# A change to a kernel

A Trainium2 kernel in raw Bass. Each change is traced through the code before it is run; then its result is given, and at the end why.

## The inputs

From the reference program:

~~~python
kernel_name = 'mk_flamingo_gated_d2_seqx_r2_3e72f8'
~~~

The reference program's inputs, by name, type and shape:

~~~text
x: float32 [2, 2048, 512]
ctx_1024: float32 [2, 154, 512]
mask_BxSxS2_ik0: int32 [2, 2048, 154]
g_xattn: float32 [2]
g_ffn: float32 [2]
L0_xattn_wq_w: float32 [512, 512]
L0_xattn_wk_w: float32 [512, 512]
L0_xattn_wv_w: float32 [512, 512]
L0_xattn_dense_w: float32 [512, 512]
L0_xattn_wq_b: float32 [512]
L0_xattn_wk_b: float32 [512]
L0_xattn_wv_b: float32 [512]
L0_xattn_dense_b: float32 [512]
L0_ffn_W1: float32 [512, 2048]
L0_ffn_b1: float32 [2048]
L0_ffn_W2: float32 [2048, 512]
L0_ffn_b2: float32 [512]
L1_xattn_Wq: float32 [512, 512]
L1_xattn_bq: float32 [512]
L1_xattn_Wk: float32 [512, 512]
L1_xattn_bk: float32 [512]
L1_xattn_Wv: float32 [512, 512]
L1_xattn_bv: float32 [512]
L1_xattn_qn_scale: float32 [512]
L1_xattn_qn_bias: float32 [512]
L1_xattn_kn_scale: float32 [512]
L1_xattn_kn_bias: float32 [512]
L1_xattn_vn_scale: float32 [512]
L1_xattn_vn_bias: float32 [512]
L1_xattn_Wo: float32 [512, 512]
L1_xattn_bo: float32 [512]
L1_ffn_w1: float32 [512, 2048]
L1_ffn_b1: float32 [2048]
L1_ffn_w2: float32 [2048, 512]
L1_ffn_b2: float32 [512]
~~~

## The kernel

This version passes the check below. Parts that the changes do not touch are left out, as marked.

~~~python
import concourse.bass as bass
from concourse import mybir
from concourse.alu_op_type import AluOpType as ALU
from contextlib import ExitStack
from dataclasses import dataclass
import math
import numpy as np
DT = mybir.dt
F32, F32R, BF16, F16, I32 = DT.float32, DT.float32r, DT.bfloat16, DT.float16, DT.int32
ACT = mybir.ActivationFunctionType
AX = mybir.AxisListType
B, S, D = 2, 2048, 512
KEYS, HEADS, DH = 154, 16, 32
INNER = 2048
P = 128
KT = D // P
MT = INNER // P
GH = P // DH
CHUNK = 512
QT = CHUNK // P
CPB = S // CHUNK
NCH = B * CPB
TAIL = KEYS - P
SLOT = 32
KPAD = P + SLOT
BIG = float(2.0 ** 100)
LN_EPS, HEAD_LN_EPS = 1e-5, 1e-6
ROUND_256 = float(1.5 * 2 ** 15)
ROUND_4 = float(1.5 * 2 ** 21)
HALF_STEP = 0.125
ROUND_IN = ROUND_256 + HALF_STEP
TO_GRID = ROUND_4 - ROUND_IN - HALF_STEP
ONES_COL = 31
T2, T8 = 2048, 8192
EARLY = 8 * T2
BD_AT = 17 * T2
MASKS = BD_AT + 19712
SMALL = MASKS + 3712
KEYS_AT = 29 * T2
MIDDLE = 42 * T2
LATE = 67 * T2
LAST = 95 * T2
ODD = 103 * T2
def hi_lo_matmul(nc, out, lhs, rhs, first, last):
    passes = ((0, 0), (0, 1), (1, 0))
    for n, (a, b) in enumerate(passes):
        done = nc.tensor.matmul(out, lhs[a], rhs[b], start=first and n == 0,
                                stop=last and n == len(passes) - 1)
    return done
# ... lines 50 to 58 left out
class Named:
    def __init__(self, nc, ctx, prefix):
        self.nc, self.ctx, self.prefix, self.sems = nc, ctx, prefix, []
        ctx.callback(self.end)
    def end(self):
        self.nc.clear_and_free_semaphores(self.sems)
        self.nc.all_engine_barrier()
    def sb(self, name, shape, dt=F32):
        return self.ctx.enter_context(self.nc.sbuf_tensor(f"{self.prefix}_{name}", shape, dt))
    def ps(self, name, shape, dt=F32):
        return self.ctx.enter_context(self.nc.psum_tensor(f"{self.prefix}_{name}", shape, dt))
    def sem(self, name):
        self.sems.append(self.nc.alloc_semaphore(f"{self.prefix}_{name}"))
        return self.sems[-1]
class Place:
    def __init__(self, nc, prefix):
        self.nc, self.prefix = nc, prefix
    def at(self, name, offset, shape, dt=F32):
        with ExitStack() as skip:
            if offset:
                skip.enter_context(self.nc.sbuf_tensor(f"{self.prefix}_{name}_skip", [P, offset // 4], F32))
            return skip.enter_context(self.nc.sbuf_tensor(f"{self.prefix}_{name}", shape, dt))
    def small(self, offset, group):
        room = [offset]
        def place(name, shape):
            tensor = self.at(f"{group}_{name}", room[0], shape)
            room[0] += -(-4 * math.prod(shape[1:]) // 32) * 32
            assert room[0] <= KEYS_AT
            return tensor
        return place
# ... lines 89 to 94 left out
        def _(sp):
            sp.dma_start(ident[:, :], ident_dram).then_inc(loaded, 16)
            sp.dma_start(gates[:, :], gates_dram).then_inc(loaded, 16)
        @block.scalar
        def _(act):
            act.wait_ge(loaded, 32)
            nc.scalar.activation(gates[:, :], gates[:, :], ACT.Tanh).then_inc(cast, 1)
            nc.scalar.activation(ident_bf[:, :], ident[:, :], ACT.Copy).then_inc(cast, 1)
class Front:
    def __init__(self, nc, ctx, pre, w, given):
        n, place = Named(nc, ctx, pre + "front"), Place(nc, pre + "front")
        self.nc, self.given = nc, given
        self.src = dict(ctx0=w["ctxT"][0], ctx1=w["ctxT"][1], wk=w["wk"], wv=w["wv"], wq=w["wq"], wd=w["wd"])
        base = dict(ctx=MIDDLE + 13 * T2, wk=KEYS_AT, wv=LAST, wq=0, wd=LAST)
        self.hi, self.lo, self.raw = ({x: place.at(f"{x}_{y}", o + T8 * i, [P, KT * D], dt)
                                       for x, o in base.items()}
                                      for i, y, dt in ((0, "hi", F32R), (1, "lo", F32R), (1, "raw", F32)))
        half = KT * D // 2
        self.parts = dict(ctx0=[(0, half)], ctx1=[(half, 2 * half)], wk=[(0, half), (half, 2 * half)],
                          wv=[(0, 2 * half)], wq=[(0, 2 * half)], wd=[(0, 2 * half)])
        self.order = ("wq", "wk", "ctx0", "ctx1", "wv", "wd") if given else \
            ("ctx0", "wk", "ctx1", "wv", "wq", "wd")
        self.loaded = {x: n.sem(f"{x}_in") for x in self.order}
        self.s_hi, self.s_lo = n.sem("s_hi"), n.sem("s_lo")
        self.stored = n.sem("stored")
    def pair(self, name):
        return self.hi[name], self.lo[name]
    def after(self, name, half=-1):
        ahead = sum(len(self.parts[x]) for x in self.order[:self.order.index(name)])
        return ahead + (len(self.parts[name]) if half < 0 else half + 1)
    def load(self, sp, name):
        (a, _), (_, b) = self.parts[name][0], self.parts[name][-1]
        sp.dma_start(self.raw[name.rstrip("01")][:, a:b].rearrange("p (k c) -> p k c", k=KT),
                     self.src[name].rearrange("(k p) c -> p k c", p=P)).then_inc(self.loaded[name], 16)
    def round_hi(self, act, name):
        x = name.rstrip("01")
        act.wait_ge(self.loaded[name], 16)
        for a, b in self.parts[name]:
            self.nc.scalar.activation(self.hi[x][:, a:b], self.raw[x][:, a:b], ACT.Copy).then_inc(self.s_hi, 1)
    def take_lo(self, dve, name):
        x = name.rstrip("01")
        for i, (a, b) in enumerate(self.parts[name]):
            dve.wait_ge(self.s_hi, self.after(name, i))
            self.nc.vector.tensor_tensor(self.lo[x][:, a:b], self.raw[x][:, a:b],
                                         self.hi[x][:, a:b].bitcast(F32), ALU.subtract).then_inc(self.s_lo, 1)
def layer_phase(nc, pre, w, ident, ident_bf, gate, gate_f, norm, place, x_in, front, ahead, src,
                mid, dst):
    with ExitStack() as ctx:
        n = Named(nc, ctx, pre + "lay")
        at = place.at
        keys = Keys(at("k_hi", KEYS_AT, [P, B, KT, KPAD], F32R),
# ... lines 146 to 150 left out
                    at("v_tail", KEYS_AT + 22528, [P, B, KT, P]))
        ctx_v, wk_s, wv_s, wq, wd = (front.pair(x) for x in ("ctx", "wk", "wv", "wq", "wd"))
        ctx_v = [x[:, :].rearrange("p (b k c) -> p b k c", b=B, k=KT) for x in ctx_v]
        k_nat = at("k_nat", MIDDLE + 21 * T2, [P, 2 * B, D])
# ... lines 155 to 181 left out
        RB = 2
# ... lines 183 to 188 left out
        LAG, HB, AB = 3, 4, 3
# ... lines 190 to 220 left out
        bank = [n.ps(f"bank{i}", [P, 512]) for i in range(2)]
# ... lines 222 to 224 left out
        hid, tr = bank, [values, sums]
        s_lo = front.s_lo
        k_rows_in, v_rows_in, v_norm_in = n.sem("k_rows_in"), n.sem("v_rows_in"), n.sem("v_norm_in")
        kv_zeroed, kv_ps, kv_bias = n.sem("kv_zeroed"), n.sem("kv_ps"), n.sem("kv_bias")
# ... lines 229 to 249 left out
        sT_ps, recip_done, widened, rT_ps, c_normed = (n.sem(s) for s in (
            "sT_ps", "recip_done", "widened", "rT_ps", "c_normed"))
        cT_hi, cT_lo = n.sem("cT_hi"), n.sem("cT_lo")
        y_ps, y_done, xg_done, stored = (n.sem(s) for s in ("y_ps", "y_done", "xg_done", "stored"))
        WB = 4
# ... lines 255 to 264 left out
        NS = HEADS + KT
        NM = KT * QT
        last = NCH - 1
        given = front.given
        made = 1 if given else 0
        PIECES = GH + 1
# ... lines 271 to 282 left out
        def _(sp):
            def load(i):
                if i:
                    sp.wait_ge(xT_ps, KT * i)
                if i == last and given:
                    sp.wait_ge(front.stored, 16)
                if i == NCH + 1:
                    sp.wait_ge(stored, 16 * NCH)
# ... lines 291 to 294 left out
            def load_masks(it):
                if it:
                    sp.wait_ge(mask_done, it)
                sp.dma_start(mask_in[:, :, :], w["mask"][it].rearrange("q p k -> p q k"))\
                    .then_inc(mask_loaded, 16)
            def load_maskT(it, i):
                if it < NCH:
                    g = PIECES * it + i
                    if g >= 2:
                        sp.wait_ge(maskT_done, g - 1)
                    sp.dma_start(maskT_in[:, g % 2, :], w["maskT"][it, i]).then_inc(maskT_in_sem[g % 2], 16)
            def load_residual(i):
                if i:
                    sp.wait_ge(stored, 16 * (i if i != NCH else last))
                else:
                    sp.wait_ge(v_placed, GH * B)
                sp.dma_start(xg[:, :, :], src_v[i] if i < NCH else mid_v[i - NCH]).then_inc(xg_loaded, 16)
            def load_last_residual():
                sp.wait_ge(xT_ps, KT * (NCH + 1))
                sp.dma_start(x_in[:, :, :], src_v[last]).then_inc(last_loaded, 16)
            def store(i):
                if i < NCH:
                    sp.wait_ge(y_done, QT * i + QT)
                    sp.dma_start(mid_v[i], (x_in if i == last else xg)[:, :, :]).then_inc(stored, 16)
                else:
                    sp.wait_ge(yf_done, QT * (i - NCH) + QT)
                    final = ahead is not None and i == 2 * NCH - 1
                    sp.dma_start(dst_v[i - NCH], xg[:, :, :]).then_inc(ahead.stored if final else stored, 16)
# ... lines 323 to 336 left out
            if not given:
                front.load(sp, "ctx0")
                front.load(sp, "wk")
                front.load(sp, "ctx1")
                load(0)
            sp.dma_start(kv_rows[:, 0, :], w["bk_rows"]).then_inc(k_rows_in, 16)
            front.load(sp, "wv")
            if not given:
                front.load(sp, "wq")
            sp.dma_start(kv_rows[:, 1, :], w["bv_rows"]).then_inc(v_rows_in, 16)
            if norm:
# ... lines 348 to 367 left out
            sp.wait_ge(kv_ps, 8)
            front.load(sp, "wd")
            if norm:
                load_masks(1)
# ... lines 372 to 439 left out
            def rstd_of(it, mv_done, eps_done, done, m, r, e):
                pool.wait_ge(mv_done, QT * it + QT)
                nc.gpsimd.tensor_tensor(r[:, :], m[:, :, 1], e, ALU.add).then_inc(eps_done, 1)
                pool.wait_ge(eps_done, it + 1)
                nc.gpsimd.tensor_tensor(r[:, :], r[:, :], minus_half[:, :], ALU.pow)\
                    .then_inc(done, 1)
            def x_rstd_of(it):
                rstd_of(it - made, x_mv, x_eps, x_rstd, mv, rstd, eps[:, 0:QT])
            def q_rstd_of(it):
                rstd_of(it, q_agg, q_eps, q_rs, q_mv, q_rstd, eps[:, QT:2 * QT])
# ... lines 450 to 467 left out
            def weights_lo(m):
                for i in range(2):
                    pool.wait_ge(w_hi, 2 * m + i + 1)
                    nc.gpsimd.tensor_tensor(tw_lo[m][:, i, :], tw_raw[m][:, i, :],
                                            tw_hi[m][:, i, :].bitcast(F32), ALU.subtract)\
                        .then_inc(w_lo, 1)
            def kv_rstd_of(u):
                pool.wait_ge(kv_agg, u + 1)
                nc.gpsimd.tensor_scalar(kv_rstd[:, u:u + 1], kv_mv[:, u, 1:2], HEAD_LN_EPS, None,
                                        ALU.add).then_inc(kv_eps, 1)
                pool.wait_ge(kv_eps, u + 1)
                nc.gpsimd.tensor_tensor(kv_rstd[:, u:u + 1], kv_rstd[:, u:u + 1], minus_half[:, 0:1],
                                        ALU.pow).then_inc(kv_rs, 1)
# ... lines 481 to 526 left out
        def _(act):
            def pick_front():
                act.wait_ge(consts_in, n_consts)
                for k in range(2):
                    nc.scalar.activation(pick[:, k * KT:(k + 1) * KT, :],
                                         pick_raw[:, k * KT:(k + 1) * KT, :], ACT.Copy)\
                        .then_inc(pick_done, 1)
# ... lines 534 to 546 left out
            def k_hi_of(b):
                act.wait_ge(k_out, KT * b + KT)
                nc.scalar.activation(keys.hi[:, b, :, :], k_all[:, b, :, :], ACT.Copy).then_inc(k_hi, 1)
            def k_bd_of(b, js):
                act.wait_ge(kv_zeroed, 4)
                act.wait_ge(k_out, KT * b + KT)
                for j in js:
                    nc.scalar.activation(keys.bd[own_rows[j], b, :, j, :], k_all[own_rows[j], b, :, 0:KEYS],
                                         ACT.Copy).then_inc(bd_done, 1)
                    nc.scalar.activation(keys.tail_hi[own_rows[j], b, :, j, :],
                                         k_all[own_rows[j], b, :, P:KPAD], ACT.Copy).then_inc(bd_done, 1)
# ... lines 558 to 574 left out
            def q_front(it, ts):
                for t in ts:
                    act.wait_ge(q_ps, KT * it + t + 1)
                    nc.scalar.activation(qT_of(it)[0][:, t, :], bank[t % 2][:, :], ACT.Identity,
                                         bias=q_col[:, 1, t:t + 1]).then_inc(q_hi, 1)
            def q_front_norm(it, ts):
                for t in ts:
                    act.wait_ge(qT_ps, KT * it + t + 1)
                    nc.scalar.activation(q_raw[:, t, :], bank[t % 2][:, :], ACT.Identity,
                                         scale=q_col[:, 0, t:t + 1], bias=q_col[:, 1, t:t + 1])\
                        .then_inc(q_filled, 1)
                    act.wait_ge(q_filled, KT * it + t + 1)
                    nc.scalar.activation(qT1[0][:, t, :], q_raw[:, t, :], ACT.Copy)\
                        .then_inc(q_hi, 1)
            def neg_front(it):
                act.wait_ge(neg_ps, it + 1)
                nc.scalar.activation(negT[:, :], sums[:, :], ACT.Copy, scale=-1.0)\
                    .then_inc(neg_done, 1)
            def exps_tail(it):
                for t in range(KT):
                    act.wait_ge(score_ps, NS * it + t + 1)
                    if it:
                        act.wait_ge(p_used, KT * (it - 1) + t + 1)
                    nc.scalar.activation(p_tail[:, t, :], score[:, t, :], ACT.Exp).then_inc(exp_done, 1)
            def exps_main(it, t):
                if KT * it + t >= 2:
                    act.wait_ge(p_used, KT * it + t - 1)
                for j in range(GH):
                    act.wait_ge(score_ps, NS * it + KT + GH * t + j + 1)
                    nc.scalar.activation(p_main[:, t % 2, j, :], score[:, j, :], ACT.Exp)\
                        .then_inc(exp_done, 1)
            def c_evict(it, t):
                act.wait_ge(c_ps, KT * it + t + 1)
                if it >= 2:
                    act.wait_ge(cT_lo, KT * (it - 2) + t + 1)
                nc.scalar.activation(c_sb[:, it % 2, t, :], values[:, :], ACT.Copy).then_inc(c_out, 1)
            def s_evict(it):
                act.wait_ge(p_used, KT * it + KT)
                if it:
                    act.wait_ge(sT_ps, it)
                else:
                    act.wait_ge(k_lo, (GH + 1) * B)
                nc.scalar.activation(s_sb[:, :], sums[:, :], ACT.Copy).then_inc(s_out, 1)
            def cT_back(it, ts):
                for t in ts:
                    act.wait_ge(c_normed, KT * it + t + 1)
                    nc.scalar.activation(cT[0][:, t, :], c_sb[:, it % 2, t, :], ACT.Copy)\
                        .then_inc(cT_hi, 1)
            def weights_hi(m):
                for i, ready in enumerate((w1_in, w2_in)):
                    act.wait_ge(ready[m % WB], 16 * (m // WB + 1))
                    nc.scalar.activation(tw_hi[m][:, i, :], tw_raw[m][:, i, :], ACT.Copy)\
                        .then_inc(w_hi, 1)
            def relu_hi(u):
                act.wait_ge(h_ps, u + 1)
                if u >= 2:
                    act.wait_ge(h_lo, u - 1)
                nc.scalar.activation(full[u % 2][:, :], hid[u % 2][:, :], ACT.Relu,
                                     bias=b1[:, u % MT:u % MT + 1]).then_inc(h_full, 1)
                act.wait_ge(h_full, u + 1)
                if u >= HB:
                    act.wait_ge(h_used, u - HB + 1)
                nc.scalar.activation(h[0][u % HB][:, :], full[u % 2][:, :], ACT.Copy)\
                    .then_inc(h_hi, 1)
            def gelu_ends(u):
                act.wait_ge(h_full, u + 1)
                if u >= 2:
                    act.wait_ge(dist, u - 1)
                nc.scalar.activation(grid[u % 2][:, :], full[u % 2][:, :], ACT.Identity,
                                     bias=grid_bias[:, 2:3]).then_inc(gridded, 1)
                act.wait_ge(gridded, u + 1)
                if u >= 2:
                    act.wait_ge(added, u - 1)
                if u >= AB:
                    act.wait_ge(h_lo, u - AB + 1)
                nc.scalar.activation(at_grid[u % AB][:, :], grid[u % 2][:, :], ACT.Gelu,
                                     bias=grid_bias[:, 0:1]).then_inc(ends, 1)
                nc.scalar.activation(at_next[u % 2][:, :], grid[u % 2][:, :], ACT.Gelu,
                                     bias=grid_bias[:, 1:2]).then_inc(ends, 1)
            def rounded_hi(u):
                act.wait_ge(added, u + 1)
                nc.scalar.activation(at_grid[u % AB][:, :], at_grid[u % AB][:, :], ACT.Identity,
                                     bias=grid_bias[:, 3:4]).then_inc(rounded, 1)
                act.wait_ge(rounded, u + 1)
                if u >= HB:
                    act.wait_ge(h_used, u - HB + 1)
                nc.scalar.activation(h[0][u % HB][:, :], at_grid[u % AB][:, :], ACT.Identity,
                                     bias=grid_bias[:, 4:5]).then_inc(h_hi, 1)
            if given:
                xT_front(0, range(KT))
            for name in (("wv",) if given else ("ctx0", "wk", "ctx1", "wv", "wq")):
                front.round_hi(act, name)
            if not given:
                xT_front(0, range(KT))
            pick_front()
            if not norm:
                q_front(0, (0, 1))
            k_out_of(0)
            k_out_of(1)
            k_bd_of(0, (0, 1))
            if not norm:
                q_front(0, (2,))
            k_bd_of(0, (2, 3))
            if not norm:
                q_front(0, (3,))
            k_hi_of(0)
            if norm:
                act.wait_ge(zeroed, n_zero)
                q_front_norm(0, range(KT))
            k_hi_of(1)
            k_bd_of(1, range(GH))
            act.wait_ge(pick_done, 2)
            for it in range(NCH):
                more = it < last
                xT_front(it + 1, (0, 1))
                neg_front(it)
                xT_front(it + 1, (2, 3))
                exps_tail(it)
                if it < B:
                    v_tail_of(it)
                if not norm:
                    if more:
                        q_front(it + 1, (0,))
                    else:
                        relu_hi(0)
                exps_main(it, 0)
                if not norm:
                    if more:
                        q_front(it + 1, (1,))
                    else:
                        relu_hi(1)
                exps_main(it, 1)
                c_evict(it, 0)
                if more and not norm:
                    q_front(it + 1, (2, 3))
                exps_main(it, 2)
                c_evict(it, 1)
                exps_main(it, 3)
                if it:
                    cT_back(it - 1, (0, 1))
                else:
                    front.round_hi(act, "wd")
                if more and norm:
                    q_front_norm(it + 1, (0, 1))
                c_evict(it, 2)
                if it:
                    cT_back(it - 1, (2, 3))
                c_evict(it, 3)
                if more and norm:
                    q_front_norm(it + 1, (2, 3))
                s_evict(it)
                if it == last - 1:
                    weights_hi(0)
                    weights_hi(1)
            if norm:
                gelu_ends(0)
                gelu_ends(1)
            weights_hi(2)
            weights_hi(3)
            if norm:
                rounded_hi(0)
                rounded_hi(1)
            cT_back(last, range(KT))
            for m in range(2, MT):
                for mm in ((4, 5, 6) if m == 2 else (m + 4,)):
                    if mm < MT:
                        weights_hi(mm)
                if m == MT - 1:
                    xT_front(NCH + 1, (0, 1))
                if norm:
                    gelu_ends(m)
                else:
                    relu_hi(m)
                if m == MT - 1:
                    xT_front(NCH + 1, (2, 3))
                if norm and m > 2:
                    rounded_hi(m - 1)
            for f in range(1, NCH):
                for m in range(MT):
                    u = MT * f + m
                    turn = m == MT - 1 and f < last
                    if turn:
                        xT_front(NCH + f + 1, (0, 1))
                    if norm:
                        gelu_ends(u)
                    else:
                        relu_hi(u)
                    if turn:
                        xT_front(NCH + f + 1, (2, 3))
                    if norm:
                        rounded_hi(u - 1)
                    if ahead and f == last and m in (8, 10, 15):
                        for name in {8: ("wq",), 10: ("wk",), 15: ("ctx0", "ctx1")}[m]:
                            ahead.round_hi(act, name)
            if norm:
                rounded_hi(MT * NCH - 1)
                for q in range(QT):
                    act.wait_ge(y_bias, QT * last + q + 1)
                    nc.scalar.activation(y_at[:, q, :], y_at[:, q, :], ACT.Identity,
                                         bias=grid_bias[:, 3:4]).then_inc(y_up, 1)
                    act.wait_ge(y_up, q + 1)
                    nc.scalar.activation(y_at[:, q, :], y_at[:, q, :], ACT.Identity,
                                         bias=grid_bias[:, 4:5]).then_inc(y_round, 1)
        @block.vector
        def _(dve):
            def norm_stats(it):
                dve.wait_ge(x_loaded, 16 * (it - made) + 16)
                for q in range(QT):
                    nc.vector.bn_stats(stats[:, q, :], x_in[:, q, :]).then_inc(x_stats, 1)
                dve.wait_ge(x_stats, QT * (it - made) + QT)
                nc.vector.memset(hold[:, :], 0.0)
                for q in range(QT):
                    nc.vector.bn_aggr(mv[:, q, :], stats[:, q, :]).then_inc(x_mv, 1)
            def norm_apply(it):
                dve.wait_ge(x_rstd, it - made + 1)
                for q in range(QT):
                    nc.vector.tensor_scalar(x_in[:, q, :], x_in[:, q, :], mv[:, q, 0:1],
                                            rstd[:, q:q + 1], ALU.subtract, ALU.mult)\
                        .then_inc(x_norm, 1)
            def mask_front(it):
                dve.wait_ge(mask_loaded, 16 * it + 16)
                if it:
                    dve.wait_ge(max_ps, NM * it)
                nc.vector.tensor_scalar(mask_add[:, :, :], mask_in[:, :, :], 0, -BIG,
                                        ALU.is_equal, ALU.mult).then_inc(mask_done, 1)
            def maskT_front(it, i):
                g = PIECES * it + i
                dve.wait_ge(maskT_in_sem[g % 2], 16 * (g // 2) + 16)
                if it:
                    dve.wait_ge(score_ps, NS * it if i else NS * (it - 1) + KT)
                nc.vector.tensor_scalar(mask_main[:, i - 1, :] if i else mask_tail[:, :],
                                        maskT_in[:, g % 2, :], 0, -BIG, ALU.is_equal,
                                        ALU.mult).then_inc(maskT_done, 1)
            def xT_front(i, ks=range(KT)):
                to, ps = (xT if i < NCH else xTf), (bank if i <= NCH else tr)
                for k in ks:
                    dve.wait_ge(xT_hi, KT * i + k + 1)
                    nc.vector.tensor_tensor(to[1][:, k, :], ps[k % 2][:, :],
                                            to[0][:, k, :].bitcast(F32), ALU.subtract)\
                        .then_inc(xT_lo, 1)
            def q_front(it, ts):
                for t in ts:
                    hi, lo = qT_of(it)
                    dve.wait_ge(q_hi, KT * it + t + 1)
                    nc.vector.scalar_tensor_tensor(lo[:, t, :], bank[t % 2][:, :],
                                                   q_col[:, 1, t:t + 1],
                                                   hi[:, t, :].bitcast(F32), ALU.add,
                                                   ALU.subtract).then_inc(q_lo, 1)
            def q_rows_front(it, qs):
                for q in qs:
                    dve.wait_ge(q_ps, QT * it + q + 1)
                    nc.vector.tensor_tensor(qn[:, q, :], bank[q % 2][:, :], q_rows[:, :], ALU.add)\
                        .then_inc(q_row, 1)
                    dve.wait_ge(q_row, QT * it + q + 1)
                    nc.vector.bn_stats(q_stats[:, q, :], qn[:, q, :]).then_inc(q_st, 1)
            def q_norm_stats(it):
                dve.wait_ge(q_st, QT * it + QT)
                nc.vector.memset(hold[:, :], 0.0)
                for q in range(QT):
                    nc.vector.bn_aggr(q_mv[:, q, :], q_stats[:, q, :]).then_inc(q_agg, 1)
            def q_norm_apply(it):
                dve.wait_ge(q_rs, it + 1)
                for q in range(QT):
                    nc.vector.tensor_scalar(qn[:, q, :], qn[:, q, :], q_mv[:, q, 0:1],
                                            q_rstd[:, q:q + 1], ALU.subtract, ALU.mult)\
                        .then_inc(q_norm, 1)
            def qT_front(it, ts):
                for t in ts:
                    dve.wait_ge(q_hi, KT * it + t + 1)
                    nc.vector.tensor_tensor(qT1[1][:, t, :], q_raw[:, t, :],
                                            qT1[0][:, t, :].bitcast(F32), ALU.subtract)\
                        .then_inc(q_lo, 1)
            def max_of(it, m):
                t, q = m // QT, m % QT
                dve.wait_ge(max_ps, NM * it + m + 1)
                heads = score[:, 2 * (m % 2):2 * (m % 2) + 2, 0:2 * KEYS]\
                    .rearrange("p a (h k) -> p a h k", h=2)
                to = maxes[:, q, :].rearrange("p (j c) -> p j c", c=DH)[:, :, t]
                nc.vector.tensor_reduce(to, heads, AX.X, ALU.max).then_inc(max_done, 1)
            def c_back(it, ts):
                for t in ts:
# ... lines 856 to 862 left out
            def lo_of(it, t):
                dve.wait_ge(cT_hi, KT * it + t + 1)
                nc.vector.tensor_tensor(cT[1][:, t, :], c_sb[:, it % 2, t, :],
                                        cT[0][:, t, :].bitcast(F32), ALU.subtract).then_inc(cT_lo, 1)
            def recip_of(it):
                dve.wait_ge(sT_ps, it + 1)
                s = sums[:, 0:QT * HEADS].rearrange("p (q t j) -> p q t j", q=QT, t=KT)
                nc.vector.reciprocal(rs[:, :, :, :].rearrange("p t q j -> p q t j"), s)\
                    .then_inc(recip_done, 1)
            def y_back(it, q):
                if q == 0:
                    dve.wait_ge(xg_done, it + 1)
                dve.wait_ge(y_ps, QT * it + q + 1)
                to = (x_in if it == last else xg)[:, q, :]
                nc.vector.scalar_tensor_tensor(to, bank[q % 2][:, :], gate, to, ALU.mult, ALU.add).then_inc(y_done, 1)
            def weights_lo_late(m):
                for i in range(2):
                    dve.wait_ge(w_hi, 2 * m + i + 1)
                    nc.vector.tensor_tensor(tw_lo[m][:, i, :], tw_raw[m][:, i, :],
                                            tw_hi[m][:, i, :].bitcast(F32), ALU.subtract)\
                        .then_inc(w_lo_late, 1)
            def relu_lo(u):
                dve.wait_ge(h_hi, u + 1)
                nc.vector.tensor_tensor(h[1][u % HB][:, :], full[u % 2][:, :],
                                        h[0][u % HB][:, :].bitcast(F32), ALU.subtract)\
                    .then_inc(h_lo, 1)
            def round_hidden(u):
                dve.wait_ge(h_ps, u + 1)
                if u >= 2:
                    dve.wait_ge(lerp, u - 1)
                nc.vector.tensor_scalar(full[u % 2][:, :], hid[u % 2][:, :],
                                        b1[:, u % MT:u % MT + 1], ROUND_IN, ALU.add, ALU.add)\
                    .then_inc(h_full, 1)
# ... lines 896 to 915 left out
            def gelu(u):
                gelu_parts(u)
                gelu_sum(u)
            def rounded_lo(u):
                dve.wait_ge(h_hi, u + 1)
                nc.vector.scalar_tensor_tensor(h[1][u % HB][:, :], at_grid[u % AB][:, :], -ROUND_256,
                                               h[0][u % HB][:, :].bitcast(F32), ALU.add,
                                               ALU.subtract).then_inc(h_lo, 1)
# ... lines 924 to 962 left out
            def k_normalise(u):
                dve.wait_ge(kv_rs, u + 1)
                nc.vector.tensor_scalar(k_nat[:, u, :], k_nat[:, u, :], kv_mv[:, u, 0:1],
                                        kv_rstd[:, u:u + 1], ALU.subtract, ALU.mult).then_inc(k_norm, 1)
# ... lines 967 to 985 left out
            if given:
                xT_front(0)
                kv_evict(0)
                kv_evict(1)
                front.take_lo(dve, "wv")
                kv_evict(2)
                kv_evict(3)
            else:
                for name in ("ctx0", "wk", "ctx1"):
                    front.take_lo(dve, name)
                norm_stats(0)
                front.take_lo(dve, "wv")
                kv_evict(0)
                norm_apply(0)
                kv_evict(1)
                kv_evict(2)
                front.take_lo(dve, "wq")
                kv_evict(3)
                xT_front(0)
# ... lines 1005 to 1046 left out
            for it in range(last):
# ... lines 1048 to 1084 left out
                else:
                    if norm:
                        v_normalise(2)
                        v_normalise(3)
                    front.take_lo(dve, "wd")
            xT_front(NCH)
            recip_of(last - 1)
# ... lines 1092 to 1176 left out
        def _(pe):
# ... lines 1178 to 1202 left out
            def kv_part(u, k):
                b, side = u % 4 // 2, u % 2
                if u == 0 and k in (0, 2):
                    pe.wait_ge(s_lo, max(front.after("wk", k // 2), front.after("ctx0")))
                elif u in (2, 4) and k == 0:
                    pe.wait_ge(s_lo, front.after("ctx1" if u == 2 else "wv"))
                if u in (4, 5) and k == 0:
                    pe.wait_ge(k_out, 2 * u - 2)
# ... lines 1211 to 1227 left out
            def q_front(it, ts):
                if it == 0:
                    pe.wait_ge(s_lo, front.after("wq"))
                pe.wait_ge(xT_lo, KT * it + KT)
                for t in ts:
# ... lines 1233 to 1243 left out
            def qT_front(it, ts):
                pe.wait_ge(q_norm, QT * it + QT)
                for t in ts:
                    if t >= 2:
                        pe.wait_ge(q_filled, KT * it + t - 1)
                    if it >= 2:
                        pe.wait_ge(c_normed, KT * (it - 2) + t + 1)
                    for q in range(QT):
                        done = nc.tensor.transpose(bank[t % 2][:, q * P:(q + 1) * P],
                                                   qn[:, q, t * P:(t + 1) * P], ident[:, :])
                    done.then_inc(qT_ps, 1)
            def max_of(it, m):
                t, q, b = m // QT, m % QT, it // CPB
                if m == 0 and norm:
                    pe.wait_ge(mask_done, it + 1)
                if q == 0:
                    pe.wait_ge(q_hi, KT * it + t + 1)
                if m >= 2:
                    pe.wait_ge(max_done, NM * it + m - 1)
                elif it:
                    pe.wait_ge(exp_done, NS * it)
                elif m:
                    pe.wait_ge(k_out, KT)
                if m == 0 and it % CPB == 0:
                    pe.wait_ge(bd_done, 2 * GH * (b + 1))
                for a in range(2):
                    to = score[:, 2 * (m % 2) + a, 0:2 * KEYS].rearrange("p (h k) -> p h k", h=2)
                    if norm:
                        nc.tensor.matmul(to, ident_bf[:, :], mask_add[:, q, :].unsqueeze(1)
                                         .broadcast_to([P, 2, KEYS]), start=True, stop=False)
                    done = nc.tensor.matmul(to, qT_of(it)[0][:, t, q * P:(q + 1) * P],
                                            keys.bd[:, b, t, 2 * a:2 * a + 2, :],
                                            start=not norm, stop=True)
                done.then_inc(max_ps, 1)
            def neg_front(it):
                pe.wait_ge(max_done, NM * it + NM)
                if it:
                    pe.wait_ge(s_out, it)
                else:
                    pe.wait_ge(kv_bias, 6)
                for q in range(QT):
                    done = nc.tensor.transpose(sums[:, q * P:(q + 1) * P], maxes[:, q, :], ident[:, :])
                done.then_inc(neg_ps, 1)
            def scores_tail(it):
                b = it // CPB
                hi, lo = qT_of(it)
                pe.wait_ge(q_lo, KT * it + KT)
                if it % CPB == 0:
                    pe.wait_ge(k_lo, (GH + 1) * (b + 1))
                for t in range(KT):
                    kt = [x[:, b, t].rearrange("p j k -> p (j k)") for x in (keys.tail_hi, keys.tail_lo)]
                    hi_lo_matmul(nc, score[:, t, :], kt, [hi[:, t, :], lo[:, t, :]], True, False)
                if norm:
                    pe.wait_ge(maskT_done, PIECES * it + 1)
                    for t in range(KT):
                        for c in range(GH):
                            nc.tensor.matmul(score[own_rows[c], t, :], ident_bf[own_rows[t], own_rows[t]],
                                             mask_tail[own_rows[t], :], start=False, stop=False,
                                             skip_group_check=True)
            def scores_tail_max(it):
                pe.wait_ge(neg_done, it + 1)
                if it == 0:
                    pe.wait_ge(pick_done, 2)
                for t in range(KT):
                    nc.tensor.matmul(score[:, t, :], pick[:, KT + t, :], negT[:, :], start=False,
                                     stop=True).then_inc(score_ps, 1)
            def scores_main(it, t):
                b = it // CPB
                rows = [slice(DH * j, DH * (j + 1)) for j in range(GH)]
                q2 = qT_of(it)
                k2 = (keys.hi, keys.lo)
                for i, (a, c) in enumerate(((0, 0), (0, 1), (1, 0))):
                    for j in range(GH):
                        if i == 0:
                            pe.wait_ge(exp_done, NS * it + GH * t + j + 1)
                        nc.tensor.matmul(score[:, j, :], k2[a][rows[j], b, t, 0:P], q2[c][rows[j], t, :],
                                         start=i == 0, stop=False)
                if norm:
                    if t == 0:
                        pe.wait_ge(maskT_done, PIECES * it + PIECES)
                    for j in range(GH):
                        for c in range(GH):
                            nc.tensor.matmul(score[own_rows[c], j, :], ident_bf[rows[j], rows[j]],
                                             mask_main[rows[j], c, :], start=False, stop=False,
                                             skip_group_check=True)
                for j in range(GH):
                    nc.tensor.matmul(score[:, j, :], pick[rows[j], t, :], negT[rows[j], :],
                                     start=False, stop=True).then_inc(score_ps, 1)
            def values_of(it, t):
                b = it // CPB
                pe.wait_ge(exp_done, NS * it + KT + GH * (t + 1))
                if KT * it + t:
                    pe.wait_ge(c_out, KT * it + t)
                else:
                    pe.wait_ge(kv_bias, 8)
                if t == 0 and it % CPB == 0:
                    pe.wait_ge(v_placed, GH * (b + 1))
                for j in range(GH):
                    own = slice(DH * j, DH * (j + 1))
                    nc.tensor.matmul(values[own, :], keys.v_tail[:, b, t, own], p_tail[:, t, :],
                                     start=True, stop=False, skip_group_check=True)
                for j in range(GH):
                    head = GH * t + j
                    done = nc.tensor.matmul(values[DH * j:DH * (j + 1), :],
                                            keys.v_main[:, b, DH * head:DH * (head + 1)],
                                            p_main[:, t % 2, j, :], start=False, stop=True,
                                            skip_group_check=True)
                done.then_inc(c_ps, 1)
                if t == 0 and it:
                    pe.wait_ge(recip_done, it)
                for j in range(GH):
                    done = nc.tensor.matmul(sums[DH * j:DH * (j + 1), :], e_main[:, t, :],
                                            p_main[:, t % 2, j, :], start=t == 0,
                                            stop=t == KT - 1, skip_group_check=True)
                if t == 0:
                    for g in range(KT):
                        done = nc.tensor.matmul(sums[DH * g:DH * (g + 1), :], e_tail[:, :],
                                                p_tail[:, g, :], start=False, stop=False,
                                                skip_group_check=True)
                done.then_inc(p_used, 1)
            def sums_front(it):
                pe.wait_ge(s_out, it + 1)
                if it < last:
                    pe.wait_ge(neg_done, it + 2)
                for q in range(QT):
                    done = nc.tensor.matmul(sums[:, q * HEADS:(q + 1) * HEADS],
                                            s_sb[:, q * P:(q + 1) * P], gather[:, :],
                                            start=True, stop=True)
                done.then_inc(sT_ps, 1)
            def recips(it, ts):
                for t in ts:
                    pe.wait_ge(widened, KT * it + t + 1)
                    if t < 2 and it == last - 1:
                        pe.wait_ge(h_full, t + 1)
                    elif t < 2 and it + 2 < NCH:
                        pe.wait_ge(q_row if norm else q_lo, KT * (it + 2) + t + 3)
                    elif t < 2:
                        pe.wait_ge(y_done, QT * (it - 1) + 3 + t)
                    elif norm and it + 2 < NCH:
                        pe.wait_ge(q_filled, KT * (it + 2) + t - 1)
                    else:
                        pe.wait_ge(c_normed, KT * it + t - 1)
                    for q in range(QT):
                        done = nc.tensor.transpose(bank[t % 2][:, q * P:(q + 1) * P],
                                                   r_wide[:, t % RB, q, :],
                                                   ident[:, :])
                    done.then_inc(rT_ps, 1)
            def y_back(it, i):
                q, k = i // KT, i % KT
                if i == 0:
                    pe.wait_ge(cT_lo, KT * it + KT)
                    if it == 0:
                        pe.wait_ge(s_lo, front.after("wd"))
                if k == 0 and q >= 2:
                    pe.wait_ge(y_done, QT * it + q - 1)
                elif k == 0 and norm and it + 2 < NCH:
                    pe.wait_ge(q_filled, KT * (it + 2) + q + 3)
                done = hi_lo_matmul(nc, bank[q % 2][:, :], [x[:, k, q * P:(q + 1) * P] for x in cT],
                                    [x[:, k * D:(k + 1) * D] for x in wd], k == 0, k == KT - 1)
                if k == KT - 1:
                    done.then_inc(y_ps, 1)
            def first_product(u):
                f, m = u // MT, u % MT
                if f == 0:
                    if m < 2:
                        pe.wait_ge(w_lo, 2 * m + 2)
                    else:
                        pe.wait_ge(w_lo_late, 2 * m - 2)
                if u == 0:
                    pe.wait_ge(xT_lo, KT * NCH + KT)
                if u in (2, 3):
                    pe.wait_ge(y_done, QT * last + u + 1)
                if u >= 2:
                    pe.wait_ge(h_full, u - 1)
                for k in range(KT):
                    if m == 0 and f:
                        pe.wait_ge(xT_lo, KT * (NCH + f) + k + 1)
                    done = hi_lo_matmul(nc, hid[u % 2][:, :],
                                        [x[m][:, 0, k * P:(k + 1) * P] for x in (tw_hi, tw_lo)],
                                        [x[:, k, :] for x in xTf], k == 0, k == KT - 1)
                done.then_inc(h_ps, 1)
            def second_product(u):
                f, m = u // MT, u % MT
                if u == 0:
                    pe.wait_ge(exp_done, NS * NCH)
                pe.wait_ge(h_lo, u + 1)
                for q in range(QT):
                    if m == 0 and f:
                        pe.wait_ge(y_bias if norm else yf_done, QT * (f - 1) + q + 1)
                    done = hi_lo_matmul(nc, score[:, q, :],
                                        [x[u % HB][:, q * P:(q + 1) * P] for x in h],
                                        [x[m][:, 1, :] for x in (tw_hi, tw_lo)], m == 0, m == MT - 1)
                    if u == MT * NCH - 1:
                        done.then_inc(h_row, 1)
                if u < MT * NCH - 1:
                    done.then_inc(h_used, 1)
            if given:
                xT_front(0, (0, 1))
            for u in range(4):
                for k in range(KT):
                    kv_part(u, k)
                if given and u == 0:
                    xT_front(0, (2, 3))
            if not given:
                xT_front(0, range(KT))
            q_front(0, (0, 1))
            for b in range(B):
                kT_front(b)
            q_front(0, (2, 3))
            if norm:
                for u in (4, 5):
                    for k in range(KT):
                        kv_part(u, k)
                qT_front(0, range(KT))
            for m in range(NM):
                max_of(0, m)
                if not norm:
                    kv_part(4 + m // KT, m % KT)
                elif m % 2 == 0:
                    kv_part(6 + m // (2 * KT), m // 2 % KT)
            for it in range(NCH):
                more = it < last
                xT_front(it + 1, (0,))
                neg_front(it)
                xT_front(it + 1, (1,))
                scores_tail(it)
                xT_front(it + 1, (2, 3))
                scores_tail_max(it)
                if it:
                    sums_front(it - 1)
                if more:
                    q_front(it + 1, (0,))
                else:
                    first_product(0)
                scores_main(it, 0)
                if more:
                    q_front(it + 1, (1,))
                else:
                    first_product(1)
                scores_main(it, 1)
                values_of(it, 0)
                if more:
                    q_front(it + 1, (2, 3))
                scores_main(it, 2)
                values_of(it, 1)
                scores_main(it, 3)
                if it:
                    recips(it - 1, (0, 1))
                if more and norm:
                    qT_front(it + 1, (0, 1))
                values_of(it, 2)
                if it:
                    recips(it - 1, (2, 3))
                if more:
                    for m in range(NM):
                        max_of(it + 1, m)
                        if m == 1:
                            values_of(it, 3)
                            if norm:
                                qT_front(it + 1, (2, 3))
                        if it and m >= 2:
                            y_back(it - 1, m - 2)
                    if it:
                        y_back(it - 1, 14)
                        y_back(it - 1, 15)
            values_of(last, 3)
            for i in range(KT * QT):
                y_back(last - 1, i)
                if i == KT - 1:
                    sums_front(last)
            recips(last, (0, 1))
            second_product(0)
            recips(last, (2, 3))
            second_product(1)
            for i in range(KT * QT):
                y_back(last, i)
            for u in range(2, MT * NCH):
                f, m = u // MT, u % MT
                first_product(u)
                if f or m >= LAG + 2:
                    if m >= LAG:
                        second_product(u - LAG)
                    elif m < 2:
                        second_product(MT * f - 2 + m)
                if m == MT - 2 and f < last:
                    xT_front(NCH + f + 1, (0, 1))
                if m == MT - 1:
                    if f < last:
                        xT_front(NCH + f + 1, (2, 3))
                    second_product(MT * f + MT - 3)
            second_product(MT * NCH - 2)
            second_product(MT * NCH - 1)
def flamingo_kernel(nc, d, out):
    with ExitStack() as ctx:
        sb = lambda name, shape, dt=F32: ctx.enter_context(nc.sbuf_tensor(name, shape, dt))
        ident, ident_bf = sb("ident", [P, P]), sb("ident_bf", [P, P], BF16)
        gates = sb("gates", [P, 4])
        streams = [nc.dram_tensor(f"stream{i}", [B * S, D], F32).ap() for i in range(3)]
        constants_phase(nc, ident, ident_bf, gates, d["ident"], d["gates"])
        x_in = Place(nc, "both").at("x_in", LATE + 5 * T8, [P, QT, D])
        ws, fronts = [], []
        for layer in range(2):
            pre = f"l{layer}_"
            w = {k[3:]: v for k, v in d.items() if k.startswith(pre)}
            ws.append(w | {k: d[k] for k in ("ctxT", "pick", "e_main", "e_tail", "gather", "mask", "maskT")})
            fronts.append(Front(nc, ctx, pre, ws[layer], given=layer == 1))
        stream = d["x"]
        for layer in range(2):
            pre = f"l{layer}_"
            to = streams[2] if layer == 0 else out
            layer_phase(nc, pre, ws[layer], ident, ident_bf, gates[:, layer:layer + 1],
                        gates[:, 2 + layer:3 + layer], layer == 1, Place(nc, pre + "at"), x_in,
                        fronts[layer], None if layer else fronts[1], stream, streams[layer], to)
            stream = to
def kernel(**inputs):
    import concourse.bacc as bacc
    from concourse.bass_utils import run_bass_kernel_spmd
    a = {k: np.asarray(v) for k, v in inputs.items()}
    rows = lambda v: np.ascontiguousarray(np.broadcast_to(v, (P, v.shape[0])))
    cols = lambda v: np.ascontiguousarray(v.reshape(-1, P).T)
    f32 = a["x"].dtype
    d = {"x": a["x"].reshape(B * S, D), "ident": np.eye(P, dtype=f32)}
    d["gates"] = rows(np.concatenate([a["g_xattn"], a["g_ffn"]]))
    c = a["ctx_1024"].transpose(0, 2, 1)
    ctxT = np.zeros((B, D, 2 * P), f32)
    ctxT[:, :, :P] = c[:, :, :P]
    for j in range(GH):
        ctxT[:, :, P + SLOT * j:P + SLOT * j + TAIL] = c[:, :, P:]
    d["ctxT"] = ctxT
    m = a["mask_BxSxS2_ik0"]
    d["mask"] = np.ascontiguousarray(m.reshape(NCH, QT, P, KEYS))
    mt = m.reshape(NCH, CHUNK, KEYS).transpose(0, 2, 1)
    maskT = np.zeros((NCH, GH + 1, P, CHUNK), m.dtype)
    for j in range(GH):
        maskT[:, 0, SLOT * j:SLOT * j + TAIL] = mt[:, P:]
        for c in range(GH):
            maskT[:, 1 + c, DH * j:DH * (j + 1)] = mt[:, DH * c:DH * (c + 1)]
    d["maskT"] = maskT
    pick = np.zeros((P, 2 * KT, P), f32)
    e_main = np.zeros((P, KT, DH), f32)
    e_tail = np.zeros((P, DH), f32)
    gather = np.zeros((P, HEADS), f32)
    for t in range(KT):
        e_main[:, t, t] = 1.0
        for j in range(GH):
            own = slice(DH * j, DH * (j + 1))
            pick[DH * j + t, t, :] = 1.0
            pick[DH * j + t, KT + t, own] = 1.0
            pick[ONES_COL, KT + t, DH * j + TAIL:DH * (j + 1)] = -BIG
            gather[DH * j + t, GH * t + j] = 1.0
            gather[DH * t + KT + j, GH * t + j] = 1.0
    for j in range(GH):
        e_tail[DH * j:DH * (j + 1), KT + j] = 1.0
    d |= {"pick": pick, "e_main": e_main, "e_tail": e_tail, "gather": gather}
    for layer, names in enumerate((("wq_w", "wk_w", "wv_w", "dense_w", "wq_b", "wk_b", "wv_b", "dense_b"),
                                   ("Wq", "Wk", "Wv", "Wo", "bq", "bk", "bv", "bo"))):
        wq, wk, wv, wd, bq, bk, bv, bd = (a[f"L{layer}_xattn_{x}"] for x in names)
        if layer == 0:
            wq, wk, wv, wd = (np.ascontiguousarray(x.T) for x in (wq, wk, wv, wd))
        p = f"l{layer}_"
        d |= {p + "wq": wq, p + "wk": wk, p + "wv": wv, p + "wd": wd}
        d |= {p + "bk_rows": rows(bk), p + "bv_rows": rows(bv), p + "bd_rows": rows(bd)}
        ffn = ("W1", "b1", "W2", "b2") if layer == 0 else ("w1", "b1", "w2", "b2")
        w1, b1, w2, b2 = (a[f"L{layer}_ffn_{x}"] for x in ffn)
        d |= {p + "w1": w1, p + "b1": cols(b1), p + "w2": w2, p + "b2_rows": rows(b2)}
        if layer == 0:
            d[p + "q_col"] = np.stack([np.ones((P, KT), f32), cols(bq)], 1)
        else:
            v = {x: a[f"L1_xattn_{x}"] for x in ("qn_scale", "qn_bias", "kn_scale", "kn_bias",
                                                "vn_scale", "vn_bias")}
            d[p + "q_col"] = np.stack([cols(v["qn_scale"]), cols(v["qn_bias"])], 1)
            d |= {p + "bq_rows": rows(bq), p + "k_scale": cols(v["kn_scale"]),
                  p + "k_bias": cols(v["kn_bias"]), p + "v_scale_rows": rows(v["vn_scale"]),
                  p + "v_bias_rows": rows(v["vn_bias"])}
    nc = bacc.Bacc("TRN2", target_bir_lowering=False, num_devices=1)
    aps = {k: nc.dram_tensor(f"in_{k}", v.shape, mybir.dt.from_np(v.dtype), kind="ExternalInput").ap()
           for k, v in d.items()}
    out = nc.dram_tensor("out", [B * S, D], F32, kind="ExternalOutput").ap()
    flamingo_kernel(nc, aps, out)
    r = run_bass_kernel_spmd(nc, [{f"in_{k}": np.ascontiguousarray(v) for k, v in d.items()}], core_ids=[0])
    return r.results[0]["out"].reshape(B, S, D)
~~~

## The check

Each version is built for the chip and then run in the instruction-level simulator with its race detector on. The run must end, and the outputs must be finite and agree with the reference within bounds. A version can fail by a data race, a semaphore race, a deadlock, NaN or inf, wrong values, a read of memory that it has not written, or a refusal by the build. The simulator fills memory that was never written with NaN and refuses most reads of bytes that still belong to an earlier tile.

## Change 1, to the kernel above

~~~diff
--- before.py
+++ after.py
@@ -714,14 +714,16 @@
                     cT_back(it - 1, (0, 1))
                 else:
                     front.round_hi(act, "wd")
+                c_evict(it, 2)
                 if more and norm:
                     q_front_norm(it + 1, (0, 1))
-                c_evict(it, 2)
+                    c_evict(it, 3)
                 if it:
                     cT_back(it - 1, (2, 3))
-                c_evict(it, 3)
                 if more and norm:
                     q_front_norm(it + 1, (2, 3))
+                else:
+                    c_evict(it, 3)
                 s_evict(it)
                 if it == last - 1:
                     weights_hi(0)
@@ -1390,10 +1392,10 @@
                     done.then_inc(rT_ps, 1)
             def y_back(it, i):
                 q, k = i // KT, i % KT
-                if i == 0:
-                    pe.wait_ge(cT_lo, KT * it + KT)
-                    if it == 0:
-                        pe.wait_ge(s_lo, front.after("wd"))
+                if q == 0 and k in (0, 3):
+                    pe.wait_ge(cT_lo, KT * it + max(k + 1, 3))
+                if i == 0 and it == 0:
+                    pe.wait_ge(s_lo, front.after("wd"))
                 if k == 0 and q >= 2:
                     pe.wait_ge(y_done, QT * it + q - 1)
                 elif k == 0 and norm and it + 2 < NCH:
@@ -1489,18 +1491,20 @@
                 scores_main(it, 3)
                 if it:
                     recips(it - 1, (0, 1))
+                values_of(it, 2)
                 if more and norm:
                     qT_front(it + 1, (0, 1))
-                values_of(it, 2)
+                    values_of(it, 3)
                 if it:
                     recips(it - 1, (2, 3))
                 if more:
                     for m in range(NM):
                         max_of(it + 1, m)
                         if m == 1:
-                            values_of(it, 3)
                             if norm:
                                 qT_front(it + 1, (2, 3))
+                            else:
+                                values_of(it, 3)
                         if it and m >= 2:
                             y_back(it - 1, m - 2)
                     if it:
~~~

### Trace

1. Diff in order.
 - ACT loop: `c_evict(it, 2)` moves ahead of `q_front_norm(it + 1, (0, 1))`. `c_evict(it, 3)` goes behind that call when `more and norm`, and otherwise into an `else` ahead of `s_evict`. Touches `values`, `c_sb`, `c_ps`, `c_out`, `cT_lo`.
 - PE `y_back`: the single wait `cT_lo >= KT*it+KT` at i=0 becomes waits at k=0 and k=3 of q=0. Touches `cT`, `bank`, `cT_lo`.
 - PE loop: `values_of(it, 2)` moves ahead of `qT_front(it + 1, (0, 1))`. In the norm layer with `more`, `values_of(it, 3)` moves from m=1 to just behind that call. Touches `values`, `sums`, `p_main`, `c_ps`, `p_used`.

2. Is each call issued exactly once?
 - ACT, norm, it=0..6: `c_evict(it, 3)` runs in the `if`, and the `else` is skipped. ACT, norm, it=7 or layer 0: only the `else` runs.
 - PE, norm, it=0..6: `values_of(it, 3)` runs in the new place, and at m=1 the branch takes `qT_front`. PE, layer 0, it=0..6: it runs at m=1 as before. At it=7 the call after the loop supplies it.
 - In layer 0 both streams come out in the old order, since the norm calls that separated them are absent. `c_ps` and `c_out` therefore still count t=0,1,2,3 for each chunk, so the loop changes matter only for layer 1, it=0..6.

3. New order for layer 1, it=3.
 - PE: `scores_main(3,3)`, `recips(2,(0,1))`, `values_of(3,2)`, `qT_front(4,(0,1))`, `values_of(3,3)`, `recips(2,(2,3))`, max 0 and 1, `qT_front(4,(2,3))`.
 - ACT: `exps_main(3,3)`, `cT_back(2,(0,1))`, `c_evict(3,2)`, `q_front_norm(4,(0,1))`, `c_evict(3,3)`, `cT_back(2,(2,3))`, `q_front_norm(4,(2,3))`, `s_evict(3)`.

4. Can those two queues wait on each other?
 - `values_of(3,2)` needs `exp_done` 20*3+4+12=76 (`exps_main(3,2)`) and `c_out` 14 (`c_evict(3,1)`). Both precede on ACT.
 - `c_evict(3,2)` needs `c_ps` 15 from `values_of(3,2)`. ACT reaches it after `cT_back(2,(0,1))`, whose `c_normed` comes from `recips(2,(0,1))`, earlier on PE.
 - `qT_front(4,(0,1))` needs `q_norm` 20 and `c_normed` 9 and 10, neither of them later on ACT or PE. `q_front_norm(4,(0,1))` then needs `qT_ps` 17 and 18.
 - `values_of(3,3)` needs `exp_done` 80 and `c_out` 15, the latter from `c_evict(3,2)`, which stands before `q_front_norm`. `c_evict(3,3)` needs `c_ps` 16 from that call.
 - `recips(2,(2,3))` needs `q_filled` 4*4+1=17 and 18, both filled before `c_evict(3,3)`. `cT_back(2,(2,3))` follows. The ACT–PE graph is acyclic.

5. Could the vector engine's unseen loop order close a cycle? Lines 1048 to 1084 are left out. The moved `values_of` calls wait only on ACT (`exp_done`, `c_out`), because the `recip_done` wait applies at t=0 alone. The evictions wait on the vector engine only through `cT_lo` 4*(it-2)+t+1. At it=3 that is 7 and 8. PE's `y_back(1, …)` ran in it=2 and waited for 8 at k=3, and PE cannot have entered it=3 without that. So these waits are already met and the moves add no dependence on vector work still to come.

6. First and last norm trips.
 - it=0: no `recips` or `cT_back`; `front.round_hi(act, "wd")` precedes `c_evict(0,2)`. Its load waits `kv_ps` 8 on SP, and the `kv_part` calls are issued by m=14 of the first max loop, before this loop. `qT_front(1, …)` has no `c_normed` wait, but `q_norm` 8 follows the `q_row` reads of both banks.
 - it=6: `qT_front(7)` needs `c_normed` 4*5+t+1, from `recips(5)`. `recips(5,(2,3))` has 5+2<8, so it waits `q_filled` 29 and 30, from `q_front_norm(7,(0,1))`. Both are available.

7. Can the earlier `values_of(it, 3)` overwrite something? `values` is rewritten after `c_out` 4it+3, so the ACT read of t=2 has finished. `p_main[:, 1]` is complete by `exp_done`. `sums` is accumulated by PE alone until `s_evict` waits `p_used` 4it+4; the next writer, `neg_front(it+1)`, waits `s_out` it+1. The Trainium skill's PSUM page has MATMULs start and complete in program order, so the completion increment on the last one covers the group. No collision is left on these banks.

8. Can the earlier `c_evict` spoil `c_sb`? It writes slot it%2. The previous owner, it-2, is finished by `cT_lo`, whose increment in `lo_of` follows the read of that column and, through `cT_hi`, ACT's own read. `c_back` works for it-1, the other slot.

9. `y_back` data. At k=0 the wait is 4it+max(1,3)=4it+3; at k=3 it is 4it+4. k=0,1,2 read columns 0 to 2 of both halves, and `lo_of` increments after `cT_hi` for its column. `c_evict` uses the same t-ordered count. The calls of `lo_of` are in omitted lines; its per-column wait and that use both describe ascending t. Column 3 may still be written while PE reads 0 to 2, but those bytes are disjoint. q=1..3 follow k=3 on the same queue.

10. `y_back` banks: did the old fourth count protect a PSUM bank? `recips` t=2 used bank 0 and t=3 used bank 1. q=0 writes bank 0: count 4it+3 follows `c_normed` 4it+3, so the t=2 read is over, which explains the floor of 3 in `max`. q=1 writes bank 1 first at i=4, after the k=3 wait for 4it+4, so the t=3 read is over too. The later norm contents are covered by `q_filled` KT*(it+2)+q+3, still at k==0 for q=0 and 1. For it=6 and 7, with no such wait, the last users are `recips` t=2 and t=3, covered the same way.

11. Does a later overwrite of `cT` rely on the removed wait? `cT_back(it+1)` needs `c_normed`, hence `recips(it+1)`, which follows every `y_back(it)` in PE order. `s_lo` for `wd` is kept at i=0, it=0.

12. Weighing: no fault follows from the printed lines. The riskiest access is the earlier write of bank 0 and read of columns 0 to 2 by `y_back`, closed by `pe.wait_ge(cT_lo, KT * it + max(k + 1, 3))`; next is the early `values_of(it, 3)`, closed by its own waits for `exp_done` and for `c_out` 4it+3, which `c_evict(it, 2)` raises. The remaining doubt is the hidden vector order. The forecast is a pass.

Verdict before the run: it passes the check (chance of passing: 90 in 100).

### Result

The version passed the check.

## Why change 1 passed

A near version failed with a data race:

~~~text
PsumBankConflict: PSUM bank conflict (core 0): PE WRITE(l0_lay_bank0) and the earlier DVE READ(l0_lay_bank0) both use PSUM bank 0, partitions 0-31, and nothing orders them: the earlier instruction is DVE instruction #424 and engine PE is only synchronized with DVE instructions through #422.
Prior Instruction I-2948 : DVE TensorTensor wait:S[l0_lay_rT_ps]>=27 out=[dt.float32@l0_at_c_sb_set+1024:[[4096, 128], [1, 512]]] in=[dt.float32@l0_at_c_sb_set+1024:[[4096, 128], [1, 512]], dt.float32@l0_lay_bank0_set:[[512, 128], [1, 512]]] op=AluOpType.mult  update:S[l0_lay_c_normed]++1
[cut]
~~~

From that version to this one:

~~~diff
--- before.py
+++ after.py
@@ -1393,6 +1393,6 @@
             def y_back(it, i):
                 q, k = i // KT, i % KT
-                if q == 0:
-                    pe.wait_ge(cT_lo, KT * it + k + 1)
+                if q == 0 and k in (0, 3):
+                    pe.wait_ge(cT_lo, KT * it + max(k + 1, 3))
                 if i == 0 and it == 0:
                     pe.wait_ge(s_lo, front.after("wd"))
~~~

The likeliest break is in `y_back`, where one `cT_lo` wait did two jobs. It made the columns of `cT` ready, and it held PE off `bank[0]` until the vector engine had read the transposes that `recips` put there. `recips` writes `bank[t % 2]`, so its last use of bank 0 is t=2 and its last use of bank 1 is t=3.

The near version waited `KT * it + k + 1`, so its first product waited only for column 0. Its message shows a DVE multiply that waits `rT_ps` >= 27, which is 4*6+2+1: it=6, t=2, reading `l0_lay_bank0`, with nothing that orders this read before PE's write. PE was synchronized with DVE through #422, and the reader is #424. The writer is likely `y_back(6, 0)`, since the message names the engine and bank but not the call.

With `max(k + 1, 3)`, the wait at k=0 is 27. That `cT_lo` count follows `cT_hi` 27, which follows `c_normed` 27, the increment on the named reader. Bank 1 is first written at i=4, after the k=3 wait for 28. In the starting kernel `KT * it + KT` covered both banks.

The deciding rule, that accesses to one bank and quadrant by two engines must be ordered, comes from the message and agrees with the Trainium skill's PSUM page. Chip behaviour is not run.

The trace in hindsight. The forecast was right, and step 10 decided it: it asked whether the fourth count protected a PSUM bank and found that 4it+3 follows the t=2 read of bank 0. That is the read the near version's message names. Steps 5, 8, 9 and 10 leaned on left-out lines: the vector engine's loop order, where `lo_of` is called, and the body of `c_back`. The message confirms one such point, that a DVE multiply reads bank 0 and increments `c_normed`. The pass settles, for the simulator, the doubt about the hidden vector order that step 12 kept open.

To carry over. When one semaphore wait is split into finer counts so that work can start earlier, list every buffer the old count protected, including the PSUM bank about to be written, and check that the first new count still covers that bank's last reader.
